# A change to a kernel

A Trainium2 kernel in Tile for eight cores. Each change is traced through the code before it is run; then its result is given, and at the end why.

## The inputs

From the reference program:

~~~python
kernel_name = 'mk_seq_postln_d1_jaxref_r8_15ba76'
_drawn_inputs = setup_float32
def setup_float32(seed: int=0):
    np.random.seed(seed)
    _w = jnp.asarray
    def _L0_attn_setup():
        import jax, jax.numpy as jnp
        import numpy as np
        D_MODEL = 256
        N_HEADS = 16
        SEQ_LEN = 256
        BATCH = 2
        BIAS_MAX = 8.0
        def alibi_bias(n_heads, seq_len, dtype):
            pos = jnp.arange(1 - seq_len, 1, dtype=dtype)
            m = jnp.arange(1, n_heads + 1, dtype=dtype) * (BIAS_MAX / n_heads)
            slopes = 1.0 / 2.0 ** m
            return pos[None, :] * slopes[:, None]
        key = jax.random.key(0)
        k1, k2, k3 = jax.random.split(key, 3)
        s = 1.0 / np.sqrt(D_MODEL)
        x = jax.random.normal(k1, (BATCH, SEQ_LEN, D_MODEL), dtype=jnp.float32)
        Wqkv = jax.random.normal(k2, (3 * D_MODEL, D_MODEL), dtype=jnp.float32) * s
        b_qkv = jnp.zeros((3 * D_MODEL,), dtype=jnp.float32)
        Wout = jax.random.normal(k3, (D_MODEL, D_MODEL), dtype=jnp.float32) * s
        b_out = jnp.zeros((D_MODEL,), dtype=jnp.float32)
        return {'x': x, 'Wqkv': Wqkv, 'b_qkv': b_qkv, 'Wout': Wout, 'b_out': b_out}
    _L0_attn_in = _L0_attn_setup()
    def _L0_ffn_setup():
        import jax, jax.numpy as jnp
        import numpy as np
        TOP_K = 8
        key = jax.random.key(0)
        k0, k1, k2, k3, k4 = jax.random.split(key, 5)
        B, S, H = (1, 128, 256)
        E, I = (64, 96)
        return {'hidden_states': jax.random.normal(k0, (B, S, H), dtype=jnp.float32), 'gate_w': jax.random.normal(k1, (E, H), dtype=jnp.float32) * 0.02, 'w1': jax.random.normal(k2, (E, H, I), dtype=jnp.float32) * 0.02, 'w3': jax.random.normal(k3, (E, H, I), dtype=jnp.float32) * 0.02, 'w2': jax.random.normal(k4, (E, I, H), dtype=jnp.float32) * 0.02}
    _L0_ffn_in = _L0_ffn_setup()
    _d = {'L0_attn_x': _L0_attn_in['x'], 'L0_attn_Wqkv': _L0_attn_in['Wqkv'], 'L0_attn_b_qkv': _L0_attn_in['b_qkv'], 'L0_attn_Wout': _L0_attn_in['Wout'], 'L0_attn_b_out': _L0_attn_in['b_out'], 'L0_ffn_gate_w': _L0_ffn_in['gate_w'], 'L0_ffn_w1': _L0_ffn_in['w1'], 'L0_ffn_w3': _L0_ffn_in['w3'], 'L0_ffn_w2': _L0_ffn_in['w2']}
    _x0 = _d['L0_attn_x']
    _d['L0_attn_x'] = jax.random.normal(jax.random.fold_in(jax.random.key(0), 1), (2, 512, 256), dtype=_x0.dtype)
    del _x0
    return _d
def setup_float32(seed=0):
    import zlib
    import numpy as np
    out = dict(_drawn_inputs(seed))
    spreads = {'L0_attn_b_qkv': (0.0, 0.1), 'L0_attn_b_out': (0.0, 0.1)}
    factors = {'L0_ffn_gate_w': 8.0, 'L0_ffn_w1': 8.0, 'L0_ffn_w3': 8.0, 'L0_ffn_w2': 8.0}
    for name, (base, spread) in spreads.items():
        noise = np.random.default_rng([zlib.crc32(name.encode()), seed]).standard_normal(out[name].shape)
        drawn = base * np.exp(spread * noise) if base else spread * noise
        out[name] = jnp.asarray(drawn.astype(out[name].dtype))
    for name, factor in factors.items():
        out[name] = (out[name] * factor).astype(out[name].dtype)
    return out
def setup_inputs():
    return {k: jnp.asarray(v).astype(jnp.bfloat16) for k, v in setup_float32(0).items()}
~~~

## The kernel

This version passes the check below. Lines that stand in the diff are not repeated here, as marked.

~~~python
import numpy as np
import ml_dtypes
from concourse import mybir
import concourse.bass as bass
AF = mybir.ActivationFunctionType
ALU = mybir.AluOpType
AX = mybir.AxisListType
BF = mybir.dt.bfloat16
F32 = mybir.dt.float32
I32 = mybir.dt.int32
GROUPS = [list(range(8))]
BHEADS = 8
LIM = 67.0
STEP = 8.0
PIECES = [(0, 3), (1, 2)]
BLK = [[(0, 0, 64, 0), (1, 64, 32, 32), (2, 96, 32, 32), (3, 128, 32, 32)], [(0, 0, 64, 0), (1, 64, 64, 0), (2, 128, 32, 32)]]
DIAG = [[0, 128], [64, 128]]
DEN_MIN = float(np.exp(-64.0))
def input_shard_spec():
    r8 = ("core_a", "core_b", "hbm")
    return {
        "L0_attn_x": ("core_a", None, None),
        "L0_ffn_w1": (r8, None, None),
        "L0_ffn_w3": (r8, None, None),
        "L0_ffn_w2": (r8, None, None),
    }
def _consts():
    bf = ml_dtypes.bfloat16
    slopes = 2.0 ** (-0.5 * (np.arange(16) + 1))
    ident = np.eye(128, dtype=np.float32)
    al = np.zeros((128, 512), np.float32)
    k = np.arange(512)
    for rg in range(4):
        for r, row in enumerate([k % 128, k % 128, k - k % 128, k - k % 128, np.ones(512), np.ones(512)]):
            al[32 * rg + r] = row
    vw = np.ones((128, 4, 16), np.float32)
    for h in range(BHEADS, 16):
        for kt in range(4):
            vw[:, kt, h] = np.exp(slopes[h] * (128 * kt + np.arange(128) - 256))
    p = np.arange(128)
    mp = np.stack([0.25 * ((p // 16) % 2 == 0), 0.25 * ((p // 16) % 2 == 1)], axis=1)
# ... lines 42 to 47 stand in the diff
    for j in range(4):
        ar = np.zeros((128, 4, 128), np.float32)
        pos = np.concatenate([128 * t + 32 * j + np.arange(32) for t in PIECES[0] + PIECES[1]])
        for h in range(16):
            m, rg, pr = h // 8, (h % 8) // 2, h % 2
            s = slopes[h]
            shi = float(np.float32(s).astype(bf))
            slo = float(np.float32(s - shi).astype(bf))
            off = -s * (pos if h < BHEADS else np.full(128, 256))
            ohi = off.astype(np.float32).astype(bf).astype(np.float64)
            olo = off - ohi
            for r, v in enumerate([shi, slo, shi, slo, ohi, olo]):
                ar[32 * rg + r, 2 * m + pr, :] = v
        mask = (p[:, None] <= 32 * j + np.arange(32)[None, :]).astype(np.float32)
        neg = np.tile(-30000.0 * (1 - mask.T), (4, 1))
        full = -30000.0 * (k[None, :] > pos[:, None])
        perj[j] = np.concatenate([ar[:, 0:2].reshape(128, 256), neg], axis=1)
        slow[j] = np.concatenate([ar.reshape(128, 512), full], axis=1)
    selx = np.zeros((128, 6, 128), np.float32)
    g = np.arange(768)
    for i in range(4):
        for e in range(8):
            selx[32 * i + e] = (g // 96 == e).reshape(6, 128)
    return first, al.astype(bf), perj.astype(bf), slow.astype(bf), selx.reshape(128, 768).astype(bf)
def kernel(tc, ins, outs):
    nc = tc.nc
    x = ins["L0_attn_x"]
    wqkv = ins["L0_attn_Wqkv"]
    bqkv = ins["L0_attn_b_qkv"]
    wout = ins["L0_attn_Wout"]
    bout = ins["L0_attn_b_out"]
    gw = ins["L0_ffn_gate_w"]
    w1, w3, w2 = ins["L0_ffn_w1"], ins["L0_ffn_w3"], ins["L0_ffn_w2"]
    out = outs[0]
    c_first, c_al, c_perj, c_slow, c_selx = _consts()
    d_first = nc.inline_tensor(c_first, name="c_first")
    d_al = nc.inline_tensor(c_al, name="c_al")
# ... lines 85 to 91 stand in the diff
        def small(shape, dt, name):
            return psm.tile(shape, dt, name=name, tag="small")
        cst = sb.tile([128, 218], BF, name="cst")
        ident = cst[:, 0:128]
        hind = cst[:, 130:138]
        thr, stp = cst[:, 138:146], cst[:, 146:154]
        vw = cst[:, 154:218].rearrange("p (t h) -> p t h", t=4)
        al = sb.tile([128, 512], BF, name="al")
        wq = sb.tile([128, 6, 256], BF, name="wq")
        xs = sb.tile([128, 4, 256], BF, name="xs")
        xq = sb.tile([128, 256], BF, name="xq")
        cj = sb.tile([128, 384], BF, name="cj")
        ar = cj[:, 0:256].rearrange("p (a c) -> p a c", a=2)
        neg = cj[:, 256:384]
        brow = sb.tile([4, 128], BF, name="brow")
        bvrow = sb.tile([2, 128], BF, name="bvrow")
        wo = sb.tile([128, 2, 256], BF, name="wo")
        bo = sb.tile([128, 256], BF, name="bo")
        gws = sb.tile([64, 256], BF, name="gws")
        w1s = sb.tile([128, 2, 768], BF, name="w1s")
        w3s = sb.tile([128, 2, 768], BF, name="w3s")
        w2s = sb.tile([128, 6, 256], BF, name="w2s")
        selx = sb.tile([128, 6, 128], BF, name="selx")
        zw = sb.tile([128, 512], BF, name="zw")
        warm = sb.tile([128, 1], F32, name="warm")
        nc.vector.memset(zw[:], 0.0)
        nc.vector.memset(warm[:], 0.0)
        nc.scalar.dma_start(out=cst[:], in_=d_first[:, :])
        nc.sync.dma_start(out=xs[:], in_=x[0, :, :].rearrange("(a p) f -> p a f", p=128))
        nc.scalar.dma_start(out=wq[:, 0:2, :], in_=wqkv[0:256, :].rearrange("(a p) f -> p a f", p=128))
        pid = nc.sync.partition_id()
        j = nc.sync.snap(pid % 4)
        nc.scalar.dma_start(out=wq[:, 2:4, :], in_=wqkv[256:512, :].rearrange("(a p) f -> p a f", p=128))
        for i, t in enumerate(PIECES[0] + PIECES[1]):
            nc.sync.dma_start(out=xq[32 * i:32 * i + 32, :], in_=x[0, bass.ds(j * 32 + 128 * t, 32), :])
        nc.scalar.dma_start(out=brow[:], in_=bqkv[0:512].rearrange("(a p) -> a p", p=128))
        nc.scalar.dma_start(out=wq[:, 4:6, :], in_=wqkv[512:768, :].rearrange("(a p) f -> p a f", p=128))
        nc.scalar.dma_start(out=al[:], in_=d_al[:, :])
        nc.sync.dma_start(out=cj[:], in_=d_perj[bass.ds(j, 1), :, :].rearrange("o p f -> p (o f)"))
        nc.scalar.activation(warm[:], warm[:], AF.Exp)
        nc.sync.dma_start(out=wo[:], in_=wout[:, :].rearrange("(a p) f -> p a f", p=128))
        for pr in range(2):
            nc.sync.dma_start(out=bvrow[pr:pr + 1, :].rearrange("o (h d) -> o h d", h=8),
                              in_=bqkv[512:768].rearrange("(o h r d) -> r o h d", o=1, r=2, d=16)[pr])
        nc.sync.dma_start(out=bo[:], in_=bout[:].rearrange("(o f) -> o f", o=1).broadcast_to([128, 256]))
        nc.sync.dma_start(out=gws[:], in_=gw[:, :])
        for kt in range(2):
            nc.sync.dma_start(out=w1s[:, kt, :].rearrange("p (e i) -> p e i", e=8),
                              in_=w1[:, kt * 128:kt * 128 + 128, :].rearrange("e p i -> p e i"))
            nc.sync.dma_start(out=w3s[:, kt, :].rearrange("p (e i) -> p e i", e=8),
                              in_=w3[:, kt * 128:kt * 128 + 128, :].rearrange("e p i -> p e i"))
        nc.sync.dma_start(out=selx[:], in_=d_selx[:, :].rearrange("p (a f) -> p a f", a=6))
        nc.sync.dma_start(out=w2s[:], in_=w2[:, :, :].rearrange("e i h -> (e i) h").rearrange("(a p) h -> p a h", p=128))
        wT = sb.tile([128, 2, 768], BF, name="wT")
        xT = sb.tile([128, 2, 512], BF, name="xT")
        xqT = sb.tile([128, 2, 128], BF, name="xqT")
        woP = sb.tile([128, 2, 256], BF, name="woP")
        woX = sb.tile([128, 2, 2, 128], BF, name="woX")
        gwT = sb.tile([128, 2, 64], BF, name="gwT")
        bias = sb.tile([128, 4], F32, name="bias")
        bv = sb.tile([128, 2], F32, name="bv")
        mpf = sb.tile([128, 2], F32, name="mpf")
        va = sb.tile([128, 4, 16, 17], BF, name="va")
        ones = sb.tile([128, 128], BF, name="ones")
        lnc = sb.tile([128, 2], F32, name="lnc")
        cwx = [sb.tile([64, 8, 4, 32], BF, name=f"cwx{i}") for i in range(2)]
        nc.gpsimd.memset(ones[:], 1.0)
        nc.gpsimd.memset(lnc[:, 0:1], 1e-5)
        nc.gpsimd.memset(lnc[:, 1:2], -0.5)
        nc.gpsimd.tensor_copy(mpf[:], cst[:, 128:130])
        nc.gpsimd.tensor_copy(va[:, :, :, 16:17], vw.unsqueeze(3))
        for i in range(2):
            nc.gpsimd.memset(cwx[i][:], 0.0)
        wp = small([128, 512], F32, "wp")
        for i in range(5):
            nc.tensor.matmul(wp[:], lhsT=zw[:, 0:128], rhs=zw[:], start=True, stop=True)
        def wsec(sec):
            t = big([128, 2, 1024], BF, "wtp")
            for kt in range(2):
# ... lines 171 to 204 stand in the diff
                nc.tensor.matmul(qp[:, m, :], lhsT=wT[:, kt, m * 128:m * 128 + 128], rhs=xqT[:, kt, :], start=kt == 0, stop=kt == 1)
# ... lines 206 to 212 stand in the diff
                nc.tensor.matmul(kp[:, m, :], lhsT=wT[:, kt, 256 + m * 128:256 + m * 128 + 128], rhs=xT[:, kt, :], start=kt == 0, stop=kt == 1)
# ... lines 214 to 228 stand in the diff
        np2 = small([128, 512], F32, "nrm")
# ... lines 230 to 244 stand in the diff
                t = 2 * t2 + tt
                for kt in range(2):
                    nc.tensor.matmul(vp[:, tt, 0:256], lhsT=xT[:, kt, t * 128:t * 128 + 128], rhs=wT[:, kt, 512:768], start=kt == 0, stop=kt == 1)
                nc.vector.tensor_tensor(va[:, t, :, 0:16], vp[:, tt, 0:256].rearrange("p (h d) -> p h d", h=16),
                                        vw[:, t, :].unsqueeze(2).broadcast_to([128, 16, 16]), ALU.mult)
        pT = [sb.tile([128, 16, 160], BF, name=f"pT{i}") for i in range(2)]
        def scores(pc, st, a, h):
            m, rg, pr = h // 8, (h % 8) // 2, h % 2
            rows, rows6 = slice(32 * rg, 32 * rg + 32), slice(32 * rg, 32 * rg + 6)
            first = h % 2 == 0
            for kt, c0, n, q0 in BLK[pc]:
                q = slice(64 * pc + q0, 64 * pc + q0 + n)
                nc.tensor.matmul(st[:, a, c0:c0 + n], lhsT=kT[rows, m, kt * 128:kt * 128 + 128], rhs=qm[rows, m, pr, q],
                                 start=first, stop=False, skip_group_check=True)
                first = False
                if h < BHEADS:
                    nc.tensor.matmul(st[:, a, c0:c0 + n], lhsT=al[rows6, kt * 128:kt * 128 + 128], rhs=ar[rows6, pr, q],
                                     start=False, stop=False, skip_group_check=True)
            for c0 in DIAG[pc]:
                nc.tensor.matmul(st[:, a, c0:c0 + 32], lhsT=neg[rows, :], rhs=cst[rows, rows], start=False, stop=True, skip_group_check=True)
        def score_step(i):
            pc, i4 = i // 4, i % 4
            st = big([128, 2, 512], F32, "st")
# ... lines 268 to 282 stand in the diff
            nc.vector.bn_stats(s6[:], src)
# ... lines 284 to 328 stand in the diff
            tx2 = small([128, 2, 64], BF, "tx1")
            for m in range(2):
                nc.tensor.transpose(tx2[:, m, :], x1l[:, m * 128:m * 128 + 128], cst[0:64, 0:64])
            nc.vector.tensor_copy(x1lT[:], tx2[:])
            lp = small([64, 64], F32, "lp")
# ... lines 334 to 339 stand in the diff
            e2 = wk.tile([64, 64], F32, name="e2")
            zz = wk.tile([64, 4], F32, name="zz")
            cwf = wk.tile([64, 64], F32, name="cwf")
            nc.vector.max(m8[:], lp[:])
            nc.vector.tensor_scalar(zz[:, 0:1], m8[:, 0:1], -0.5, None, ALU.mult)
            nc.scalar.activation(ee[:], lp[:], AF.Tanh, bias=zz[:, 0:1], scale=0.5)
            nc.vector.match_replace(lr[:], m8[:], lp[:], -3.0e38)
            nc.vector.tensor_scalar(lr[:], lr[:], -2.0e38, None, ALU.is_le)
            nc.vector.tensor_scalar(e2[:], ee[:], -1.0, 1.0, ALU.mult, ALU.add)
            nc.vector.reciprocal(e2[:], e2[:])
            nc.vector.scalar_tensor_tensor(ee[:], ee[:], 1.0, e2[:], ALU.add, ALU.mult, accum_out=zz[:, 1:2])
# ... lines 351 to 411 stand in the diff
            def gu(pc, mt):
                p = big([128, 2, 512], F32, "gu")
                for wi, wsb in enumerate((w1s, w3s)):
                    for kt in range(2):
                        nc.tensor.matmul(p[:, wi, :], lhsT=wsb[:, kt, mt * 128:mt * 128 + 128], rhs=xT_all[pc][:, :, kt, :],
                                         start=kt == 0, stop=kt == 1)
                nc.scalar.activation(gs[pc][:, mt, :], p[:, 0, :], AF.Silu)
                nc.vector.tensor_tensor(gs[pc][:, mt, :], gs[pc][:, mt, :], p[:, 1, :], ALU.mult)
            def cwbc(pc):
                for i in range(3):
                    p = big([128, 2, 512], F32, "cwp")
                    for b in range(2):
                        mt = 2 * i + b
                        rows = slice(32 * (mt % 4), 32 * (mt % 4) + 32)
                        nc.tensor.matmul(p[:, b, :], lhsT=selx[rows, mt, :], rhs=cwR[pc][rows, :, :], start=True, stop=True)
# ... lines 427 to 473 stand in the diff
~~~

## The check

Each version is built for the chip and then run in the instruction-level simulator with its race detector on. The run must end, and the outputs must be finite and agree with the reference within bounds. A version can fail by a data race, a semaphore race, a deadlock, NaN or inf, wrong values, a read of memory that it has not written, or a refusal by the build. The simulator fills memory that was never written with NaN and refuses most reads of bytes that still belong to an earlier tile. Tile gives a tile its slot at its first write; tiles of one tag take their slots in the order in which the code first writes them, while other ready work may be reordered; a deadlock over slots is found when the kernel is built.

## Change 1, to the kernel above

~~~diff
--- before.py
+++ after.py
@@ -42,6 +42,7 @@
     hind = (p[:, None] // 16 == np.arange(8)[None, :]).astype(np.float32)
     thr = np.tile((4 * (LIM + STEP * np.arange(8))) ** 2, (128, 1))
     stp = np.full((128, 8), -STEP)
+    stp[:, 7] = -1e30
     first = np.concatenate([ident, mp, hind, thr, stp, vw.reshape(128, 64)], axis=1).astype(bf)
     perj = np.zeros((4, 128, 384), np.float32)
     slow = np.zeros((4, 128, 1024), np.float32)
@@ -85,7 +86,8 @@
     d_perj = nc.inline_tensor(c_perj, name="c_perj")
     d_slow = nc.inline_tensor(c_slow, name="c_slow")
     d_selx = nc.inline_tensor(c_selx, name="c_selx")
-    with tc.sbuf_pool(name="sb", bufs=1) as sb, tc.sbuf_pool(name="wk", bufs=3) as wk, \
+    ET = mybir.EngineType
+    with tc.manual_schedule(engines={ET.PE, ET.Activation, ET.DVE, ET.Pool}), tc.sbuf_pool(name="sb", bufs=1) as sb, tc.sbuf_pool(name="wk", bufs=3) as wk, \
             tc.psum_pool(name="pb", bufs=3) as pb, tc.psum_pool(name="psm", bufs=2) as psm:
         def big(shape, dt, name):
             return pb.tile(shape, dt, name=name, tag="big")
@@ -171,34 +173,35 @@
                 for a in range(2):
                     nc.tensor.transpose(t[:, kt, a * 128:a * 128 + 128], wq[:, 2 * sec + a, kt * 128:kt * 128 + 128], ident)
             return t
+        qf = sb.tile([128, 2, 128], BF, name="qf")
+        qm = sb.tile([128, 2, 2, 128], BF, name="qm")
+        qs = sb.tile([128, 2, 128], BF, name="qs")
+        ks = sb.tile([128, 2, 512], BF, name="ks")
+        kT = sb.tile([128, 2, 512], BF, name="kT")
+        nq = sb.tile([128, 1], BF, name="nq")
+        nq1 = sb.tile([1, 1], BF, name="nq1")
+        rq = sb.tile([128, 8], F32, name="rq")
+        nk = sb.tile([128, 1], F32, name="nk")
+        nk2 = sb.tile([128, 1], F32, name="nk2")
+        viol = sb.tile([128, 8], BF, name="viol")
+        okx = sb.tile([128, 8], F32, name="okx")
+        shf = sb.tile([128, 1], F32, name="shf")
         tx = big([128, 2, 1024], BF, "xtp")
         for kt in range(2):
             for a in range(4):
                 nc.tensor.transpose(tx[:, kt, a * 128:a * 128 + 128], xs[:, a, kt * 128:kt * 128 + 128], ident)
         nc.scalar.activation(xT[:, 0, :], tx[:, 0, 0:512], AF.Copy)
-        ts2 = small([128, 512], BF, "tsm")
         nc.vector.tensor_copy(xT[:, 1, :], tx[:, 1, 0:512])
         tq = wsec(0)
         nc.vector.tensor_copy(wT[:, :, 0:256], tq[:, :, 0:256])
+        ts2 = small([128, 512], BF, "tsm")
         for kt in range(2):
             nc.tensor.transpose(ts2[:, kt * 128:kt * 128 + 128], xq[:, kt * 128:kt * 128 + 128], ident)
         nc.tensor.transpose(ts2[:, 256:260], brow[:, :], cst[0:4, 0:4])
         nc.scalar.activation(xqT[:], ts2[:, 0:256].rearrange("p (a f) -> p a f", a=2), AF.Copy)
-        nc.vector.tensor_copy(bias[:], ts2[:, 256:260])
         tk = wsec(1)
         nc.vector.tensor_copy(wT[:, :, 256:512], tk[:, :, 0:256])
-        qf = sb.tile([128, 2, 128], BF, name="qf")
-        qm = sb.tile([128, 2, 2, 128], BF, name="qm")
-        qs = sb.tile([128, 2, 128], BF, name="qs")
-        ks = sb.tile([128, 2, 512], BF, name="ks")
-        nq = sb.tile([128, 1], BF, name="nq")
-        nq1 = sb.tile([1, 1], BF, name="nq1")
-        rq = sb.tile([128, 8], F32, name="rq")
-        nk = sb.tile([128, 1], F32, name="nk")
-        viol = sb.tile([128, 8], BF, name="viol")
-        okx = sb.tile([128, 8], F32, name="okx")
-        ok = sb.tile([128, 1], F32, name="ok")
-        shf = sb.tile([128, 1], F32, name="shf")
+        nc.vector.tensor_copy(bias[:], ts2[:, 256:260])
         qp = small([128, 2, 128], F32, "qp")
         for m in range(2):
             for kt in range(2):
@@ -206,7 +209,6 @@
         for m in range(2):
             nc.scalar.activation(qs[:, m, :], qp[:, m, :], AF.Square, bias=bias[:, m:m + 1])
         nc.vector.tensor_tensor(qf[:], qp[:], bias[:, 0:2].unsqueeze(2).broadcast_to([128, 2, 128]), ALU.add)
-        kT = sb.tile([128, 2, 512], BF, name="kT")
         kp = big([128, 2, 512], F32, "kp")
         for m in range(2):
             for kt in range(2):
@@ -214,15 +216,17 @@
         np_ = small([128, 512], F32, "nrm")
         for m in range(2):
             nc.tensor.matmul(np_[:, 8 * m:8 * m + 8], lhsT=qs[:, m, :], rhs=hind, start=True, stop=True)
-        nc.vector.tensor_reduce(nq[:], np_[:, 0:16], AX.X, ALU.max)
-        nc.tensor.matmul(np_[0:1, 16:144], lhsT=nq[:], rhs=ident, start=True, stop=True)
         for m in range(2):
             nc.scalar.activation(ks[:, m, :], kp[:, m, :], AF.Square, bias=bias[:, 2 + m:3 + m])
-        nc.vector.tensor_scalar(kT[:, 0, :], kp[:, 0, :], bias[:, 2:3], None, ALU.add)
-        nc.vector.tensor_reduce(nq1[:], np_[0:1, 16:144], AX.X, ALU.max)
-        nc.tensor.matmul(np_[:, 144:145], lhsT=ones[0:1, :], rhs=nq1[:], start=True, stop=True)
         for pr in range(2):
             nc.vector.tensor_scalar(qm[:, :, pr, :], qf[:], mpf[:, pr:pr + 1], None, ALU.mult)
+        nc.vector.tensor_reduce(nq[:], np_[:, 0:16], AX.X, ALU.max)
+        nc.vector.tensor_scalar(kT[:, 0, :], kp[:, 0, :], bias[:, 2:3], None, ALU.add)
+        tv = wsec(2)
+        nc.tensor.matmul(np_[0:1, 16:144], lhsT=nq[:], rhs=ident, start=True, stop=True)
+        nc.vector.tensor_reduce(nq1[:], np_[0:1, 16:144], AX.X, ALU.max)
+        nc.vector.tensor_copy(wT[:, :, 512:768], tv[:, :, 0:256])
+        nc.tensor.matmul(np_[:, 144:145], lhsT=ones[0:1, :], rhs=nq1[:], start=True, stop=True)
         nc.vector.tensor_scalar(nk[:], np_[:, 144:145], 1e-20, None, ALU.add)
         nc.vector.reciprocal(nk[:], nk[:])
         nc.vector.tensor_scalar(rq[:], thr, nk[:], None, ALU.mult)
@@ -230,15 +234,11 @@
         for m in range(2):
             for t in range(4):
                 nc.tensor.matmul(np2[:, 32 * m + 8 * t:32 * m + 8 * t + 8], lhsT=ks[:, m, t * 128:t * 128 + 128], rhs=hind, start=True, stop=True)
-        nk2 = sb.tile([128, 1], F32, name="nk2")
         nc.vector.tensor_reduce(nk2[:], np2[:, 0:64], AX.X, ALU.max)
         nc.vector.tensor_scalar(viol[:], rq[:], nk2[:], None, ALU.is_lt)
         nc.tensor.matmul(np2[:, 64:72], lhsT=ones[:], rhs=viol[:], start=True, stop=True)
         nc.vector.scalar_tensor_tensor(okx[:], np2[:, 64:72], 0.5, stp, ALU.is_gt, ALU.mult, accum_out=shf[:])
-        nc.vector.tensor_scalar(ok[:], okx[:, 7:8], -1.0, None, ALU.is_gt)
         nc.vector.tensor_scalar(kT[:, 1, :], kp[:, 1, :], bias[:, 3:4], None, ALU.add)
-        tv = wsec(2)
-        nc.vector.tensor_copy(wT[:, :, 512:768], tv[:, :, 0:256])
         def vproj(t2):
             vp = big([128, 2, 512], F32, "vp")
             for tt in range(2):
@@ -268,15 +268,52 @@
             for hh in range(2):
                 for b in range(2):
                     scores(pc, st[:, :, 160 * hh:160 * hh + 160], b, 4 * i4 + 2 * b + hh)
-            nc.scalar.activation(pT[pc][:, 4 * i4:4 * i4 + 4, :].rearrange("p (b h) c -> p b (h c)", b=2), st[:, :, 0:320], AF.Exp,
-                                 scale=ok[:], bias=shf[:])
+            nc.scalar.activation(pT[pc][:, 4 * i4:4 * i4 + 4, :].rearrange("p (b h) c -> p b (h c)", b=2), st[:, :, 0:320], AF.Exp, bias=shf[:])
         def pv_step(cp, pc, i4):
-            for h in range(4 * i4, 4 * i4 + 4):
-                pr = h % 2
-                for kt, c0, n, q0 in BLK[pc]:
-                    nc.tensor.matmul(cp[64 * pr + q0:64 * pr + q0 + n, h // 2, 0:17], lhsT=pT[pc][:, h, c0:c0 + n], rhs=va[:, kt, h, :],
-                                     start=h < 2 and kt == 0, stop=True, skip_group_check=True)
-        def layernorm(src, dst, n):
+            blks = [(kt, c0 + d, q0 + d) for kt, c0, n, q0 in BLK[pc] for d in range(0, n, 32)]
+            for h0 in range(4 * i4, 4 * i4 + 4, 2):
+                for kt, c0, q0 in blks:
+                    for h in (h0, h0 + 1):
+                        p0 = 64 * (h % 2) + q0
+                        nc.tensor.matmul(cp[p0:p0 + 32, h // 2, 0:17], lhsT=pT[pc][:, h, c0:c0 + 32], rhs=va[:, kt, h, :],
+                                         start=h < 2 and kt == 0, stop=True, skip_group_check=True)
+        x1f = [sb.tile([64, 256], F32, name=f"x1f{i}") for i in range(2)]
+        def woprep():
+            nc.gpsimd.tensor_copy(woX[:].rearrange("p a r (h d) -> p a r h d", h=8), wo[:].rearrange("p a (h r d) -> p a r h d", r=2, d=16))
+            tw = big([128, 2, 1024], BF, "wtp")
+            for pr in range(2):
+                for a in range(2):
+                    nc.tensor.transpose(tw[:, pr, a * 128:a * 128 + 128], woX[:, a, pr, :], ident)
+                nc.tensor.transpose(tw[:, pr, 256:320], gws[:, pr * 128:pr * 128 + 128], cst[0:64, 0:64])
+            nc.tensor.transpose(tw[:, 0, 320:322], bvrow[:, :], cst[0:2, 0:2])
+            nc.vector.tensor_copy(woP[:], tw[:, :, 0:256])
+            nc.vector.tensor_copy(gwT[:], tw[:, :, 256:320])
+            nc.vector.tensor_copy(bv[:], tw[:, 0, 320:322])
+        def t_ctx(pc, cp):
+            ctx = wk.tile([128, 128], BF, name="ctx")
+            den = wk.tile([128, 8], F32, name="den")
+            rec = wk.tile([128, 8], F32, name="rec")
+            nc.vector.tensor_scalar(den[:], cp[:, :, 16], 1e-30, None, ALU.max)
+            nc.vector.reciprocal(rec[:], den[:])
+            nc.vector.tensor_tensor(ctx[:].rearrange("p (h d) -> p h d", h=8), cp[:, :, 0:16],
+                                    rec[:].unsqueeze(2).broadcast_to([128, 8, 16]), ALU.mult)
+            return ctx, den
+        def t_res(pc):
+            yp = small([64, 256], F32, "yp")
+            idp = cst[:, 64 * pc:64 * pc + 64]
+            nc.tensor.matmul(yp[:], lhsT=idp, rhs=xq[:], start=True, stop=False)
+            nc.tensor.matmul(yp[:], lhsT=idp, rhs=bo[:], start=False, stop=False)
+            return yp
+        def t_ctxT(ctx):
+            ctxT = wk.tile([128, 2, 64], BF, name="ctxT")
+            tc2 = small([128, 128], BF, "tc2")
+            nc.tensor.transpose(tc2[:], ctx[:], ident)
+            nc.vector.tensor_tensor(ctxT[:], tc2[:].rearrange("p (r q) -> p r q", r=2), bv[:].unsqueeze(2).broadcast_to([128, 2, 64]), ALU.add)
+            return ctxT
+        def t_out(yp, ctxT):
+            for pr in range(2):
+                nc.tensor.matmul(yp[:], lhsT=ctxT[:, pr, :], rhs=woP[:, pr, :], start=False, stop=pr == 1)
+        def t_stats(src, n):
             s6 = wk.tile([n, 6], F32, name="s6")
             mv = wk.tile([n, 2], F32, name="mv")
             rs = wk.tile([n, 2], F32, name="rs")
@@ -284,45 +321,19 @@
             nc.vector.bn_aggr(mv[:], s6[:])
             nc.gpsimd.tensor_tensor(rs[:, 1:2], mv[:, 1:2], lnc[0:n, 0:1], ALU.add)
             nc.gpsimd.tensor_tensor(rs[:, 0:1], rs[:, 1:2], lnc[0:n, 1:2], ALU.pow)
-            nc.vector.tensor_scalar(dst, src, mv[:, 0:1], rs[:, 0:1], ALU.subtract, ALU.mult)
             return mv, rs
-        xT_all = [sb.tile([128, 8, 2, 64], BF, name=f"xTa{i}") for i in range(2)]
-        cwR = [sb.tile([128, 8, 64], BF, name=f"cwR{i}") for i in range(2)]
-        cwS = [sb.tile([128, 8, 64], BF, name=f"cwS{i}") for i in range(2)]
-        yR = [sb.tile([128, 8, 128], BF, name=f"yR{i}") for i in range(2)]
-        yS = [sb.tile([128, 8, 128], BF, name=f"yS{i}") for i in range(2)]
-        oR = [sb.tile([64, 8, 256], BF, name=f"oR{i}") for i in range(2)]
-        x1T = [sb.tile([128, 2, 64], BF, name=f"x1T{i}") for i in range(2)]
-        x1 = [sb.tile([64, 256], BF, name=f"x1{i}") for i in range(2)]
-        shared = [t[:] for l in (xT_all, cwR, yR, oR) for t in l]
-        yps = {}
-        def tail1(pc, cp):
-            ctx = wk.tile([128, 128], BF, name="ctx")
-            rec = wk.tile([128, 8], F32, name="rec")
-            nc.vector.reciprocal(rec[:], cp[:, :, 16])
-            nc.vector.tensor_tensor(ctx[:].rearrange("p (h d) -> p h d", h=8), cp[:, :, 0:16],
-                                    rec[:].unsqueeze(2).broadcast_to([128, 8, 16]), ALU.mult)
-            ctxT = wk.tile([128, 2, 64], BF, name="ctxT")
-            yp = big([64, 256], F32, "yp")
-            idp = cst[:, 64 * pc:64 * pc + 64]
-            nc.tensor.matmul(yp[:], lhsT=idp, rhs=xq[:], start=True, stop=False)
-            nc.tensor.matmul(yp[:], lhsT=idp, rhs=bo[:], start=False, stop=False)
-            tc2 = small([128, 128], BF, "tc2")
-            nc.tensor.transpose(tc2[:], ctx[:], ident)
-            nc.vector.tensor_tensor(ctxT[:], tc2[:].rearrange("p (r q) -> p r q", r=2), bv[:].unsqueeze(2).broadcast_to([128, 2, 64]), ALU.add)
-            for pr in range(2):
-                nc.tensor.matmul(yp[:], lhsT=ctxT[:, pr, :], rhs=woP[:, pr, :], start=False, stop=pr == 1)
-            return yp
-        def tail2(pc, yp):
-            mv, rs = layernorm(yp[:], x1[pc][:], 64)
+        def t_norm(dst, src, st):
+            nc.vector.tensor_scalar(dst, src, st[0][:, 0:1], st[1][:, 0:1], ALU.subtract, ALU.mult)
+        def t_x1T(pc):
             tx1 = small([128, 2, 64], BF, "tx1")
             for m in range(2):
                 nc.tensor.transpose(tx1[:, m, :], x1[pc][:, m * 128:m * 128 + 128], cst[0:64, 0:64])
             nc.vector.tensor_copy(x1T[pc][:], tx1[:])
+        def t_x1f(pc, yp, st):
             nm = wk.tile([64, 1], F32, name="nm")
-            nc.vector.scalar_tensor_tensor(nm[:], mv[:, 0:1], -1.0, rs[:, 0:1], ALU.mult, ALU.mult)
-            nc.scalar.activation(x1f[pc][:], yp[:], AF.Identity, bias=nm[:], scale=rs[:, 0:1])
-        def router(pc):
+            nc.vector.scalar_tensor_tensor(nm[:], st[0][:, 0:1], -1.0, st[1][:, 0:1], ALU.mult, ALU.mult)
+            nc.scalar.activation(x1f[pc][:], yp[:], AF.Identity, bias=nm[:], scale=st[1][:, 0:1])
+        def r_logits(pc):
             x1l = wk.tile([64, 256], BF, name="x1l")
             x1lT = wk.tile([128, 2, 64], BF, name="x1lT")
             nc.gpsimd.tensor_tensor(x1l[:], x1f[pc][:], x1[pc][:], ALU.subtract)
@@ -334,6 +345,8 @@
             for i, l in enumerate((x1T[pc], x1lT)):
                 for m in range(2):
                     nc.tensor.matmul(lp[:], lhsT=l[:, m, :], rhs=gwT[:, m, :], start=i + m == 0, stop=i + m == 2)
+            return lp
+        def r_top(pc, lp):
             m8 = wk.tile([64, 8], F32, name="m8")
             lr = wk.tile([64, 64], F32, name="lr")
             ee = wk.tile([64, 64], F32, name="ee")
@@ -351,61 +364,75 @@
             nc.vector.scalar_tensor_tensor(cwf[:], lr[:], 1.0, ee[:], ALU.mult, ALU.mult, accum_out=zz[:, 2:3])
             nc.vector.scalar_tensor_tensor(zz[:, 3:4], zz[:, 1:2], 1e-20, zz[:, 2:3], ALU.mult, ALU.add)
             nc.vector.reciprocal(zz[:, 3:4], zz[:, 3:4])
-            nc.vector.tensor_scalar(cwx[pc][:, :, 0, 0:8], cwf[:].rearrange("p (s e) -> p s e", s=8), zz[:, 3:4], None, ALU.mult)
-            for rep in range(1, 4):
-                nc.gpsimd.tensor_copy(cwx[pc][:, :, rep, 0:8], cwx[pc][:, :, 0, 0:8])
+            nc.vector.tensor_scalar(cwx[pc][:, :, :, 0:8], cwf[:].rearrange("p (s e) -> p s e", s=8).unsqueeze(2).broadcast_to([64, 8, 4, 8]),
+                                    zz[:, 3:4], None, ALU.mult)
+        def r_cw(pc):
             tcw = small([128, 8, 64], BF, "tcw")
             for s in range(8):
                 nc.tensor.transpose(tcw[:, s, :], cwx[pc][:, s, :, :].rearrange("p r e -> p (r e)"), cst[0:64, 0:64])
             nc.vector.tensor_copy(cwS[pc][:], tcw[:])
-        x1f = [sb.tile([64, 256], F32, name=f"x1f{i}") for i in range(2)]
-        for i in range(3):
-            score_step(i)
-            if i < 2:
-                vproj(i)
-        nc.gpsimd.tensor_copy(woX[:].rearrange("p a r (h d) -> p a r h d", h=8), wo[:].rearrange("p a (h r d) -> p a r h d", r=2, d=16))
-        tw = big([128, 2, 1024], BF, "wtp")
-        for pr in range(2):
-            for a in range(2):
-                nc.tensor.transpose(tw[:, pr, a * 128:a * 128 + 128], woX[:, a, pr, :], ident)
-            nc.tensor.transpose(tw[:, pr, 256:320], gws[:, pr * 128:pr * 128 + 128], cst[0:64, 0:64])
-        nc.tensor.transpose(tw[:, 0, 320:322], bvrow[:, :], cst[0:2, 0:2])
-        nc.vector.tensor_copy(woP[:], tw[:, :, 0:256])
-        nc.vector.tensor_copy(gwT[:], tw[:, :, 256:320])
-        nc.vector.tensor_copy(bv[:], tw[:, 0, 320:322])
+        xT_all = [sb.tile([128, 8, 2, 64], BF, name=f"xTa{i}") for i in range(2)]
+        cwR = [sb.tile([128, 8, 64], BF, name=f"cwR{i}") for i in range(2)]
+        cwS = [sb.tile([128, 8, 64], BF, name=f"cwS{i}") for i in range(2)]
+        yR = [[sb.tile([128, 8, 64], BF, name=f"yR{i}{k}") for k in range(2)] for i in range(2)]
+        yS = [[sb.tile([128, 8, 64], BF, name=f"yS{i}{k}") for k in range(2)] for i in range(2)]
+        oR = [sb.tile([64, 8, 256], BF, name=f"oR{i}") for i in range(2)]
+        x1T = [sb.tile([128, 2, 64], BF, name=f"x1T{i}") for i in range(2)]
+        x1 = [sb.tile([64, 256], BF, name=f"x1{i}") for i in range(2)]
+        shared = [t[:] for l in (xT_all, cwR, yR[0], yR[1], oR) for t in l]
+        score_step(0)
+        score_step(1)
+        vproj(0)
+        score_step(2)
+        vproj(1)
+        woprep()
+        score_step(3)
         cp = [small([128, 8, 32], F32, "cp") for i in range(2)]
         pv_step(cp[0], 0, 0)
-        score_step(3)
+        score_step(4)
         pv_step(cp[0], 0, 1)
-        score_step(4)
+        score_step(5)
         pv_step(cp[0], 0, 2)
-        score_step(5)
+        score_step(6)
         pv_step(cp[0], 0, 3)
-        score_step(6)
+        ctx0, den0 = t_ctx(0, cp[0])
         score_step(7)
         nc.scalar.activation(warm[:], warm[:], AF.Silu)
-        yp0 = tail1(0, cp[0])
-        tail2(0, yp0)
-        with tc.collective(replica_groups=GROUPS, shared_outs=shared, sems=9) as cc:
+        ctxT0 = t_ctxT(ctx0)
+        yp0 = t_res(0)
+        pv_step(cp[1], 1, 0)
+        t_out(yp0, ctxT0)
+        st0 = t_stats(yp0[:], 64)
+        pv_step(cp[1], 1, 1)
+        pv_step(cp[1], 1, 2)
+        t_norm(x1[0][:], yp0[:], st0)
+        t_x1T(0)
+        pv_step(cp[1], 1, 3)
+        with tc.collective(replica_groups=GROUPS, shared_outs=shared, sems=10) as cc:
             def xcast(pc):
                 cc.remote_dma_broadcast_einops(xT_all[pc][:].rearrange("p r a f -> p r (a f)"), x1T[pc][:].rearrange("p a f -> p (a f)"),
                                                remote_sem=cc.sems[pc], repeat="R p f -> S p R f")
             def cwcast(pc):
                 cc.remote_dma_broadcast_einops(cwR[pc][:], cwS[pc][:], remote_sem=cc.sems[2 + pc], rearrange="R p S f -> S p R f")
             xcast(0)
-            for i in range(4):
-                pv_step(cp[1], 1, i)
-            yp1 = tail1(1, cp[1])
-            tail2(1, yp1)
+            t_x1f(0, yp0, st0)
+            ctx1, den1 = t_ctx(1, cp[1])
+            ctxT1 = t_ctxT(ctx1)
+            yp1 = t_res(1)
+            t_out(yp1, ctxT1)
+            st1 = t_stats(yp1[:], 64)
+            lp0 = r_logits(0)
+            t_norm(x1[1][:], yp1[:], st1)
+            t_x1T(1)
             xcast(1)
-            router(0)
+            t_x1f(1, yp1, st1)
+            r_top(0, lp0)
+            r_cw(0)
             cwcast(0)
-            router(1)
+            lp1 = r_logits(1)
+            r_top(1, lp1)
+            r_cw(1)
             cwcast(1)
-            cc.wait_inc(cc.sems[0], 16, acquire=[xT_all[0][:]])
-            cc.wait_inc(cc.sems[1], 16, acquire=[xT_all[1][:]])
-            cc.wait_inc(cc.sems[2], 16, acquire=[cwR[0][:]])
-            cc.wait_inc(cc.sems[3], 16, acquire=[cwR[1][:]])
             asb = [sb.tile([128, 6, 512], BF, name=f"asb{i}") for i in range(2)]
             cwB = [sb.tile([128, 6, 512], BF, name=f"cwB{i}") for i in range(2)]
             gs = [sb.tile([128, 6, 512], BF, name=f"gs{i}") for i in range(2)]
@@ -427,47 +454,57 @@
                     nc.scalar.activation(cwB[pc][:, 2 * i:2 * i + 2, :], p[:], AF.Copy)
             def acw(pc, mt):
                 nc.vector.tensor_tensor(asb[pc][:, mt, :], gs[pc][:, mt, :], cwB[pc][:, mt, :], ALU.mult)
-            def yout(pc):
-                for ht in range(2):
-                    p = small([128, 512], F32, "yps")
-                    for mt in range(6):
-                        nc.tensor.matmul(p[:], lhsT=w2s[:, mt, ht * 128:ht * 128 + 128], rhs=asb[pc][:, mt, :], start=mt == 0, stop=mt == 5)
-                    if ht == 0:
-                        nc.vector.tensor_copy(yS[pc][:, :, 64 * ht:64 * ht + 64], p[:].rearrange("p (r f) -> p r f", r=8))
-                    else:
-                        nc.scalar.activation(yS[pc][:, :, 64 * ht:64 * ht + 64], p[:].rearrange("p (r f) -> p r f", r=8), AF.Copy)
-                cc.remote_dma_broadcast_einops(yR[pc][:], yS[pc][:], remote_sem=cc.sems[4 + pc], rearrange="R p S f -> S p R f")
-                cc.wait_inc(cc.sems[4 + pc], 16, acquire=[yR[pc][:]])
+            def yout(pc, ht):
+                p = small([128, 512], F32, "yps")
+                for mt in range(6):
+                    nc.tensor.matmul(p[:], lhsT=w2s[:, mt, ht * 128:ht * 128 + 128], rhs=asb[pc][:, mt, :], start=mt == 0, stop=mt == 5)
+                pv = p[:].rearrange("p (r f) -> p r f", r=8)
+                nc.vector.tensor_copy(yS[pc][ht][:, 0:4, :], pv[:, 0:4, :])
+                nc.scalar.activation(yS[pc][ht][:, 4:8, :], pv[:, 4:8, :], AF.Copy)
+                cc.remote_dma_broadcast_einops(yR[pc][ht][:], yS[pc][ht][:], remote_sem=cc.sems[4 + 2 * pc + ht], rearrange="R p S f -> S p R f")
             def final(pc):
                 zp = small([64, 256], F32, "zp")
                 nc.tensor.matmul(zp[:], lhsT=cst[0:64, 0:64], rhs=x1[pc][:], start=True, stop=True)
                 for ht in range(2):
+                    cc.wait_inc(cc.sems[4 + 2 * pc + ht], 16, acquire=[yR[pc][ht][:]])
                     for r in range(8):
-                        nc.tensor.matmul(zp[:, 128 * ht:128 * ht + 128], lhsT=yR[pc][:, r, 64 * ht:64 * ht + 64], rhs=ident,
+                        nc.tensor.matmul(zp[:, 128 * ht:128 * ht + 128], lhsT=yR[pc][ht][:, r, :], rhs=ident,
                                          start=False, stop=True, skip_group_check=True)
                 ob = wk.tile([64, 256], BF, name="ob")
-                layernorm(zp[:], ob[:], 64)
-                cc.remote_dma_broadcast_einops(oR[pc][:], ob[:], remote_sem=cc.sems[6 + pc], repeat="R p f -> S p R f")
-                cc.wait_inc(cc.sems[6 + pc], 16, acquire=[oR[pc][:]])
+                st = t_stats(zp[:], 64)
+                t_norm(ob[:], zp[:], st)
+                cc.remote_dma_broadcast_einops(oR[pc][:], ob[:], remote_sem=cc.sems[8 + pc], repeat="R p f -> S p R f")
+            def store(pc):
+                cc.wait_inc(cc.sems[8 + pc], 16, acquire=[oR[pc][:]])
                 for i in range(2):
                     t = PIECES[pc][i]
                     for b in range(2):
                         eng = nc.sync if b == 0 else nc.scalar
                         eng.dma_start(out=out[b, 128 * t:128 * t + 128, :].rearrange("(j q) d -> q j d", j=4),
                                       in_=oR[pc][32 * i:32 * i + 32, 4 * b:4 * b + 4, :])
+            cc.wait_inc(cc.sems[0], 16, acquire=[xT_all[0][:]])
             for mt in range(6):
                 gu(0, mt)
+            cc.wait_inc(cc.sems[1], 16, acquire=[xT_all[1][:]])
+            cc.wait_inc(cc.sems[2], 16, acquire=[cwR[0][:]])
+            gu(1, 0)
             cwbc(0)
             for mt in range(6):
                 acw(0, mt)
-            for mt in range(2):
-                gu(1, mt)
-            yout(0)
-            for mt in range(2, 6):
-                gu(1, mt)
+            gu(1, 1)
+            gu(1, 2)
+            yout(0, 0)
+            yout(0, 1)
+            gu(1, 3)
+            gu(1, 4)
+            gu(1, 5)
+            cc.wait_inc(cc.sems[3], 16, acquire=[cwR[1][:]])
             cwbc(1)
+            final(0)
             for mt in range(6):
                 acw(1, mt)
-            final(0)
-            yout(1)
+            yout(1, 0)
+            yout(1, 1)
+            store(0)
             final(1)
+            store(1)
~~~

### Trace

1. Hunks in diff order.
- `stp[:, 7] = -1e30` changes one constant column.
- `tc.manual_schedule(engines={ET.PE, ET.Activation, ET.DVE, ET.Pool})` wraps the body.
- The qf..shf tiles move up, `ok` is removed, and the first writes of `ts2` and the `bias` copy move.
- `kT`, `nq`, `tv` and `nk2` are reordered.
- `score_step` drops `scale=ok[:]`.
- `pv_step` is split into 32-row output blocks.
- `tail1`, `tail2` and `layernorm` become `t_ctx`, `t_res`, `t_ctxT`, `t_out`, `t_stats`, `t_norm`, `t_x1T` and `t_x1f`. `yp` moves from tag "big" to tag "small".
- `router` becomes `r_logits`, `r_top` and `r_cw`, with one broadcast write of `cwx`.
- `yR` and `yS` are split per half, and `sems` goes from 9 to 10.
- The main order, waits, `final` and `store` are rewritten.

2. Constant and shift. `stp` column 7 is -1e30, finite in bf16. `okx` is (count > 0.5) * stp, with the sum in `shf`. With no violation at level 7 the product is a zero, so `shf` is -8 times the number of violated levels. With a violation, Exp receives about -1e30 and gives 0; `t_ctx` then divides by `max(.., 1e-30)`, so no division by zero occurs. The old line `ok = okx[:, 7:8] > -1.0` gave scale 1 in the normal case. Dropping it changes nothing there.

3. Moved early tiles. `nk2`, `kT` and the others are declared before use, and each is written before it is read: `nq` by `tensor_reduce`, then the matmul into `np_[0:1, 16:144]`, then `nq1`, then column 144, then `nk`. The `bias` copy now follows `wT[:, :, 256:512]` but precedes the Squares that read it. These close.

4. Early tag "small", 2 slots. Order of first write: `wp`, `ts2`, `qp`, `np_`, `np2`. `qp` needs `wp` or `ts2` finished; `wp` has only its five matmuls. `np_` needs `ts2` finished: the Copy into `xqT` and the `bias` copy both stand earlier. `np2` needs `qp` finished: the Squares and the `qf` add stand earlier. No cycle.

5. Early tag "big", 3 slots. Order: `tx`, `tq`, `tk`, `kp`, `tv`, `st0`, `st1`, `vp` and so on. `kp` takes the slot of `tx`, `tv` that of `tq`, `st0` that of `tk`. `st1` needs `tv`, copied to `wT` earlier. The next tile needs `kp`, whose last reader, `kT[:, 1, :]`, is written before `score_step(0)`. This closes.

6. `pv_step`. For pc=0 the blocks are kt=0 at c0 0 and 32, q0 0 and 32, then kt 1, 2, 3 at c0 64, 96, 128 with q0=32. p0 is 64*(h%2)+q0, so 0, 32, 64 or 96: legal quadrant starts. `start` is true for h<2 and kt==0, once per quadrant; for the later heads the bits in their columns are clear and the first matmul overwrites. PSUM zero regions are per bank and quadrant, as the Trainium skill's PSUM page states, so the four starts do not disturb each other. Arithmetic stands.

7. Tag "small" in the tail, by hand. After `np2` the order of first writes in the main sequence is:
- `cp[0]` in `pv_step(cp[0], 0, 0)`
- `tc2` in `t_ctxT(ctx0)`
- `yp0` in `t_res(0)`
- `cp[1]` in `pv_step(cp[1], 1, 0)`
- `tx1` in `t_x1T(0)`
- then `tc2` and `yp1` for piece 1.

Call the slots A and B. `cp[0]` is in A and `tc2` in B. `t_ctx(0, cp[0])` reads A for the last time before `t_ctxT(ctx0)`, so `yp0` takes A. The ADD into `ctxT` ends `tc2`, so `cp[1]` takes B. No trouble to this point.

8. Question: which slot does `tx1` of `t_x1T(0)` get? `cp[1]` in B has had blocks 0, 1 and 2. Block 3, `pv_step(cp[1], 1, 3)`, stands after `t_x1T(0)`, and its reader `t_ctx(1, cp[1])` is inside the collective block, later still. `yp0` in A has been read by `t_stats` and `t_norm`, but `t_x1f(0, yp0, st0)` still reads it through `nc.scalar.activation(x1f[pc][:], yp[:], AF.Identity, ...)`, after `xcast(0)`. Both slots are therefore held when the transposes into `tx1` are due.

9. Can A be released without `tx1`? The activation into `x1f` needs `nm`, written by `nc.vector.scalar_tensor_tensor(nm[:], ...)`. On VectorE that stands behind `nc.vector.tensor_copy(x1T[pc][:], tx1[:])`, which waits for the transposes into `tx1`. With VectorE among the manually scheduled engines, its order is the written one. So A waits for `nm`, `nm` for the copy, the copy for `tx1`, and `tx1` for A or B.

10. Can B be released without `tx1`? Its release needs `t_ctx(1)`, which needs the block 3 matmuls; on TensorE those follow the `tx1` transposes. On VectorE `t_ctx(1)` also follows the `x1T` copy. So B waits for `tx1` as well. Both ways out lead back to the same transpose.

11. Does some reading of the pools break the cycle? `psm` has `bufs=2`, and `small` passes `tag="small"` for every one of these names, so `cp`, `yp`, `tc2` and `tx1` share two slots. `yp` uses `small` here, where the earlier code used `big`. With free reordering the `nm` op and block 3 could have gone ahead of the `tx1` transposes; that freedom is what `tc.manual_schedule` removes on PE, DVE and Activation. The Trainium skill does not say what that call does; the reading rests on its name and its engine list.

12. Remaining places, briefly. Semaphores: 0-1 for `xT_all`, 2-3 for `cwR`, 4-7 as 4+2*pc+ht, 8-9 for `oR`, ten in all and matching `sems=10`. Each has one cast and one wait of 16. `yS[pc][ht]` is written in ranges 0:4 and 4:8, by VectorE and ScalarE, both reading bank `p`; both are reads of one tile, and Tile orders same-bank pairs. The `cwx` broadcast fills reps 0-3, columns 0:8, as the old copies did. `final(0)` before `acw(1, ..)` waits only on sems 4 and 5, cast earlier by `yout(0, 0)` and `yout(0, 1)`. None of these fails.

13. Weighing. The slot cycle at `t_x1T(0)` holds on every schedule that keeps written order on TensorE and VectorE, and it is met when the build allocates slots, before any value is computed. No earlier refusal shows in the printed lines. The forecast is a deadlock over the "small" slots, between `tx1` on one side and `yp0` and `cp[1]` on the other. The remaining doubt is only whether the manual schedule truly pins the written order.

Verdict before the run: it deadlocks (chance of passing: 6 in 100).

### Result

The version deadlocked.

~~~text
concourse.bass_interp.DeadlockException: Deadlock detected!
Tile tx1_734 (needed by I-735, InstMatmult from kernel.py::330) is waiting for a slot of tag 'small' of pool 'psm' (bufs=2); all of that tag's slots are held by cp_457, yp_661.
If the tiles on a line above must be live at the same time, raise bufs= for their tag or give some of them another tag.
Core 0, ins I-736, InstMatmult from kernel.py::330 deadlocked waiting for instruction I-735, InstMatmult from kernel.py::330 to start in instruction I-736
Core 0, ins I-737, InstTensorCopy from kernel.py::331 deadlocked waiting for instruction I-735, InstMatmult from kernel.py::330 to complete in instruction I-737
Core 0, ins I-737, InstTensorCopy from kernel.py::331 deadlocked waiting for instruction I-736, InstMatmult from kernel.py::330 to complete in instruction I-737
Core 0, ins I-738, InstMatmult from kernel.py::278 deadlocked waiting for instruction I-736, InstMatmult from kernel.py::330 to start in instruction I-738
Core 0, ins I-739, InstMatmult from kernel.py::278 deadlocked waiting for instruction I-738, InstMatmult from kernel.py::278 to start in instruction I-739
Core 0, ins I-740, InstMatmult from kernel.py::278 deadlocked waiting for instruction I-738, InstMatmult from kernel.py::278 to start in instruction I-740
Core 0, ins I-741, InstMatmult from kernel.py::278 deadlocked waiting for instruction I-739, InstMatmult from concourse/kernel
~~~

## Trying a fix

Steps 8 to 10 found this fault: `tx1_734` waits in 'small' behind `yp_661`, which is `yp0`, and `cp_457`, which is `cp[1]`. Moving only `t_x1f(0, yp0, st0)` earlier would repeat it in `t_x1T(1)`, behind `yp1` and `lp0`. Giving `yp` the tag "big" again mends both.

~~~diff
--- before.py
+++ after.py
@@ -300,5 +300,5 @@
             return ctx, den
         def t_res(pc):
-            yp = small([64, 256], F32, "yp")
+            yp = big([64, 256], F32, "yp")
             idp = cst[:, 64 * pc:64 * pc + 64]
             nc.tensor.matmul(yp[:], lhsT=idp, rhs=xq[:], start=True, stop=False)
~~~

`yp0` and `yp1` take slots of "big" after the tile of `score_step(7)`, and both `t_x1f` calls release them before the first `gu`. In "small", `tx1` takes the slot of `tc2`, and `lp0` shares with short tiles only. Pool sizes stay, so the PSUM total is unchanged. What remains is a fault that the deadlock hid in the rewritten collective part, such as a race or a refusal. Chance of passing: 82 in 100.

The patched version passed the check.

The run confirms that `yp` in "big" removes the cycle. The patch cures the fault, though it was not run on a chip, and gives up only the move of `yp` to "small". Neither the predicted repeat at `t_x1T(1)` nor the `t_x1f` order was run alone.

## Why change 1 failed

A new tile of a full tag needs a holder whose last access, with all that this access waits for, can finish without that tile's users. Before the change `yp` was in "big", and `cp[1]` was first written after `tail2(0, yp0)`, so neither of them held a slot of "small" when `tx1` was due. There was also no `tc.manual_schedule` to keep the `nm` op and block 3 behind the users of `tx1`.

On a chip. The build stops while the instructions are being ordered, so no program exists and nothing reaches a chip.

The trace in hindsight. The forecast was right, for the right cause; steps 8 to 10 decided it. One detail of step 1 is false, without effect on the verdict: the first write of `ts2` does not move. Only its `small(...)` call does; its transposes follow `nc.vector.tensor_copy(wT[:, :, 0:256], ...)` in both versions, and a tile gets its slot at its first write.

Step 11 read `tc.manual_schedule` as pinning the written order. The message, with one matmul of block 3 held behind a `tx1` transpose, bears that out for TensorE. It shows no such pair for the order on VectorE, but fits it.

The trace missed the second cycle of the same kind, at `t_x1T(1)`, which the fix's cause names. No run showed it alone; in the patched version `yp1` is in "big", so that cycle is absent.

To carry over. When a change fixes engine order, moves a tile to another tag or moves a first write or a last reader, list the tiles of that tag still awaiting a write or a reader at each first write. If they fill `bufs`, check for each one whether its last access, or anything which that access waits for on any engine, stands behind the new tile's users. If this is so for all of them, and a fixed engine order or a data dependence keeps it behind them, the build deadlocks.
